# A change to a kernel

A Trainium2 kernel in raw Bass. Each change is traced through the code before it is run; then its result is given, and at the end why.

## The inputs

From the reference program:

~~~python
kernel_name = 'mk_decoder_postln_d2_seqx_r2_49fa31'
~~~

The reference program's inputs, by name, type and shape:

~~~text
x: float32 [2, 2048, 512]
ctx_1024: float32 [2, 77, 512]
L0_attn_A: float32 [512, 16, 16]
L0_attn_Bp: float32 [512, 16]
L0_attn_Cp: float32 [512, 16]
L0_attn_Dp: float32 [512]
L0_attn_Wg: float32 [512, 512]
L0_attn_bg: float32 [512]
L0_attn_gamma: float32 [512]
L0_attn_beta: float32 [512]
L0_xattn_Wk: float32 [512, 512]
L0_xattn_Wv: float32 [512, 512]
L0_xattn_bv: float32 [512]
L0_xattn_Wq: float32 [512, 512]
L0_xattn_bq: float32 [512]
L0_xattn_Wo: float32 [512, 512]
L0_xattn_bo: float32 [512]
L0_ffn_w_gate: float32 [1536, 512]
L0_ffn_w_up: float32 [1536, 512]
L0_ffn_w_down: float32 [512, 1536]
L1_attn_in_proj_w: float32 [2048, 512]
L1_attn_conv_w: float32 [1024, 1, 4]
L1_attn_conv_b: float32 [1024]
L1_attn_x_proj_w: float32 [33, 1024]
L1_attn_dt_proj_w: float32 [1024, 1]
L1_attn_dt_proj_b: float32 [1024]
L1_attn_A_log: float32 [16]
L1_attn_D: float32 [1024]
L1_attn_out_proj_w: float32 [512, 1024]
L1_attn_ln_g: float32 [1024]
L1_attn_ln_b: float32 [1024]
L1_xattn_Wq: float32 [512, 512]
L1_xattn_bq: float32 [512]
L1_xattn_Wk: float32 [512, 512]
L1_xattn_bk: float32 [512]
L1_xattn_Wv: float32 [512, 512]
L1_xattn_bv: float32 [512]
L1_xattn_Wo: float32 [512, 512]
L1_xattn_bo: float32 [512]
L1_ffn_rhs: float32 [512, 512]
~~~

## The kernel

This version passes the check below. Parts that the changes do not touch are left out, as marked.

~~~python
from contextlib import ExitStack
import numpy as np
import concourse.bass as bass
from concourse import mybir
ALU = mybir.AluOpType
ACT = mybir.ActivationFunctionType
AX = mybir.AxisListType
F32 = mybir.dt.float32
BF16 = mybir.dt.bfloat16
I16 = mybir.dt.int16
B, L, D = 2, 2048, 512
T = B * L
P = 128
# ... lines 14 to 28 left out
TB = 512
class Scope:
    def __init__(self, nc, ctx, stage):
        self.nc, self.ctx, self.stage, self.sems, self.free = nc, ctx, stage, [], {}
        ctx.callback(self.close)
    def start(self):
        nc = self.nc
        engines = [nc.gpsimd, nc.vector, nc.scalar, nc.tensor, nc.sync]
        for i, sem in enumerate(self.sems):
            engines[i % len(engines)].sem_inc(sem, 1 + self.free.get(sem.name, 0))
# ... lines 39 to 47 left out
    def sem(self, name, free=0):
        self.sems.append(self.nc.alloc_semaphore(name=f"{self.stage}_{name}"))
        if free:
            self.free[self.sems[-1].name] = free
        return self.sems[-1]
# ... lines 53 to 57 left out
def front_stage(nc, x_t, wg_t, bg, xgp, ac_pk, b_pk, dp_pk, e0, mask, ident, keep, hp_d, ctx_t, cw, ffn_w, ffn_t):
    HB = G // GB
    NS = 4
# ... lines 61 to 69 left out
    with ExitStack() as ctx:
        s = Scope(nc, ctx, "gp")
        msk, idn = keep["msk"], s.sb("idn", [P, P])
# ... lines 73 to 138 left out
        def _(sp):
# ... lines 140 to 159 left out
            for t, v in ((acin, ac_pk), (bin_, b_pk), (msk, mask), (idn, ident), (e0s, e0), (dp, dp_pk)):
# ... lines 161 to 221 left out
        def _(pe):
# ... lines 223 to 234 left out
            def turn_weights(j, o):
                n = j // 3
                pe.wait_ge(f3, 1 + n + 1)
                for k in range(4):
                    cols = slice((j % 3 * 4 + k) * P, (j % 3 * 4 + k + 1) * P)
                    last = nc.tensor.transpose(o[:, k * P:(k + 1) * P], wf[:, n % 2, cols], idn[:])
                last.then_inc(ftr, 1)
            def context_product(j, o):
# ... lines 243 to 250 left out
                elif j < 14:
# ... lines 252 to 255 left out
                elif j < 16:
# ... lines 257 to 259 left out
                elif j < 20:
# ... lines 261 to 301 left out
            nc.tensor.transpose(pg[0:G, 0, 0:P], h[:], idn[:]).then_inc(h_tr, 1)
        @block.scalar
        def _(act):
# ... lines 305 to 334 left out
            def keep_context(j, o):
# ... lines 336 to 338 left out
                elif j < 8:
                    last = nc.scalar.activation(vp[:, j - 4], o[:, 0:NC], ACT.Identity, bias=bv0[:, j - 4:j - 3])
                elif j < 12:
                    last = nc.scalar.activation(keep["k1"][:, j - 8], o[:, 0:NC], ACT.Identity, bias=bk1[:, j - 8:j - 7])
                elif j < 14:
                    last = nc.scalar.copy(keep["v1"][:, j - 12], o[0:LC])
                elif j < 16:
                    last = nc.scalar.copy(keep["vo0"][0:LC, j - 14], o[0:LC])
                elif j < 20:
# ... lines 348 to 380 left out
        def _(dve):
# ... lines 382 to 408 left out
            def turn(i, m, u):
                dve.wait_ge(p_bd[u], 1 + i * SQ + m + 1)
                if m == 0:
                    dve.wait_ge(sq[u], 1 + i * SQ)
                nc.vector.transpose(tbd[:, u].rearrange("p g n -> p (g n)"), pbd[:, u].rearrange("p g n -> p (g n)")).then_inc(t_bd[u], 1)
            def quantise(n, part):
# ... lines 415 to 419 left out
                elif part == 1:
# ... lines 421 to 424 left out
                elif part == 2:
                    dve.wait_ge(fiv, 1 + n + 1)
                    nc.vector.tensor_tensor(wb, wb, winv[:, b].unsqueeze(2).broadcast_to([P, HID // 32, 32]), ALU.mult).then_inc(f1, 1)
                elif part == 3:
# ... lines 429 to 433 left out
            for c, (i, m, u) in enumerate(STEPS):
# ... lines 435 to 438 left out
                turn(i, m, u)
# ... lines 440 to 444 left out
def ssm_stage(nc, xgp, keep, hp_d, ygp):
    HB = G // GB
    NP = HB // 2
# ... lines 448 to 450 left out
    with ExitStack() as ctx:
# ... lines 452 to 461 left out
        S = s.sb("S", [P, 2, GB, CW])
# ... lines 463 to 496 left out
        def _(pool):
# ... lines 498 to 523 left out
            for i in range(NP):
                for l in range(1, LV):
# ... lines 526 to 530 left out
                    if l == 5 and i + 1 < NP:
                        inputs(i + 1)
                if i + 1 < NP:
                    pairs(i + 1)
        @block.vector
        def _(dve):
            def turn(i):
                for u in range(2):
                    dve.wait_ge(bex[u], 1 + i + 1)
                    dve.wait_ge(vmm[u], 1 + i)
                    nc.vector.transpose(rg[:, u].rearrange("p g n -> p (g n)"), be[:, u].rearrange("p g n -> p (g n)")).then_inc(rgd[u], 1)
            turn(0)
            for i in range(NP):
# ... lines 544 to 554 left out
                if i + 1 < NP:
                    turn(i + 1)
        @block.scalar
        def _(act):
            for g in range(GB):
                act.dma_start(U[:, 1, g], xv[1, g]).then_inc(loaded[1], 16)
            for i in range(NP):
# ... lines 562 to 572 left out
            for u in range(2):
                act.wait_ge(stored[u], 1 + NP * 16 * GB)
        @block.tensor
        def _(pe):
            for i in range(NP):
# ... lines 578 to 585 left out
                for l in range(NS_):
                    for u in range(2):
# ... lines 588 to 590 left out
                        elif l < LV:
                            pe.wait_ge(bdx[u], 1 + i * (LV - 1) + l)
                        pe.wait_ge(kad[u], 1 + i * NS_ + l)
                        for g in range(GB):
                            if l == 0:
                                kv, bm, sv = sums(u)[:, g], b0[:, u, i % 2, g], evens(u)[:, g]
                            elif l < LV:
# ... lines 598 to 638 left out
def attn0_stage(nc, ygp, x_d, gamma, beta, bo, ident, keep, x2_d, ffn_t, hand):
# ... lines 640 to 645 left out
    with ExitStack() as ctx:
        s = Scope(nc, ctx, "at0")
        idn = hand["idn"]
# ... lines 649 to 691 left out
        def _(sp):
# ... lines 693 to 698 left out
            sp.dma_start(idn[:], ident).then_inc(idl, 16)
# ... lines 700 to 749 left out
        def _(pe):
            pe.wait_ge(idl, 1 + 16)
            pe.wait_ge(set_, 4)
            def turn_y(n):
                pe.wait_ge(yin[n % 2], 1 + (n // 2 + 1) * NU * 16)
                for u in range(NU):
                    pe.wait_ge(aok, 1 + max((n - 1) * NU + u + 1, 0))
                    for k in range(KD):
                        last = nc.tensor.transpose(yps[:, u, k * P:(k + 1) * P], yt[:, n % 2, u, k], idn[:])
                    last.then_inc(ytr, 1)
            def turn_x1(m):
                pe.wait_ge(res, 1 + max(m - 1, 0) * NU)
                for u in range(NU):
# ... lines 763 to 765 left out
                    for k in range(KD):
                        last = nc.tensor.transpose(big[:, u % 2, k * P:(k + 1) * P], x1[:, m % 4, u, k * P:(k + 1) * P], idn[:])
# ... lines 768 to 778 left out
            def attend(m):
                pe.wait_ge(pte, 1 + m)
                for u in range(NU):
                    pe.wait_ge(prn, 1 + m * NU + u + 1)
                    last = nc.tensor.transpose(pps[0:LC, u], pr[:, u], idn[:])
# ... lines 784 to 805 left out
            nc.tensor.transpose(sps[0:1, 0:P], am1[:], idn[:]).then_inc(amt, 1)
# ... lines 807 to 964 left out
def ffn_stage(nc, R0, downT, ffn_t, hand, x2_d, up_d, gate_d, g2_d, x3_d):
# ... lines 966 to 975 left out
    with ExitStack() as ctx:
        s = Scope(nc, ctx, "ff")
        idn, scx, R1, x = hand["idn"], hand["scx"], hand["w"], hand["x"]
# ... lines 979 to 1041 left out
        def turned(b):
            p, h = quad(b)
            return 2 * p + 2 + h // 2 if h in (1, 3) and p + 1 < QP else None
# ... lines 1045 to 1254 left out
        def _(pe):
            def transposes(n, ks):
                for k in ks:
# ... lines 1258 to 1260 left out
                    for a in range(4):
                        last = nc.tensor.transpose(ps[:, j % 2, a * P:(a + 1) * P], xb[n % 2][:, a, k * P:(k + 1) * P], idn[:])
# ... lines 1263 to 1297 left out
            def free(b, r):
                if b > 1:
                    pe.wait_ge(cb, combined(b - 1, r))
            def block_of_four(b):
# ... lines 1302 to 1313 left out
                free(b, 0)
# ... lines 1315 to 1317 left out
                if turned(b) is not None:
                    transposes(turned(b), (0, 1))
                pe.wait_ge(kc, 1 + 3 * (b - 1) + 2)
                times(BP, wsums(b, 2), xsums(b, 2), True, mp)
                free(b, 3)
# ... lines 1323 to 1325 left out
                free(b, 2)
                times(BR, quarter(b, 1, 1), xsums(b, 3), False, mr)
                if turned(b) is not None:
                    transposes(turned(b), (2, 3))
# ... lines 1330 to 1386 left out
        def _(act):
# ... lines 1388 to 1416 left out
            for b in range(1, NQB):
                keep_sum(b, "m1", 0)
                keep_sum(b, "m6", 3)
                if turned(b) is not None:
                    copy_xt(turned(b), (0, 1))
                keep_sum(b, "m7", 2)
                if turned(b) is not None:
                    copy_xt(turned(b), (2, 3))
# ... lines 1425 to 1485 left out
        def _(dve):
# ... lines 1487 to 1508 left out
            def largest(t):
                if t >= NG:
                    dve.wait_ge(ev, 1 + CL + t - NG + 1)
                elif t < CL:
# ... lines 1513 to 1536 left out
            for b in range(1, NQB):
# ... lines 1538 to 1547 left out
                if b + 1 < NQB and turned(b + 1) is not None and turned(b + 1) > 2:
                    round_x(turned(b + 1))
# ... lines 1550 to 1737 left out
NS = 16
NX = 2 * NS + 1
def inner_stage(nc, x3_d, ident, win_t, conv_w, conv_b, xp_t, dtw, dtb, a_log, sel_b, keepA, flag, u_d, dt_d, w_d, xd_d, xt_d):
    NB = T // TB
    with ExitStack() as ctx:
        s = Scope(nc, ctx, "in")
        idn = s.sb("idn", [P, P])
# ... lines 1745 to 1788 left out
        def on_dve(m, c):
            return m == NB - 1 and c % 2 == 1
        def after(m, c, pool_sem, dve_sem):
            if on_dve(m, c):
# ... lines 1793 to 1795 left out
        def _(sp):
            sp.dma_start(x[:], xr[0]).then_inc(xin, 16)
            sp.dma_start(idn[:], ident).then_inc(idl, 16)
# ... lines 1799 to 1803 left out
            for n in range(NB + 2):
# ... lines 1805 to 1823 left out
                elif l >= 0:
# ... lines 1825 to 1839 left out
        def _(pe):
            pe.wait_ge(idl, 17)
            pe.wait_ge(ones, 2)
            def transposes(n):
                pe.wait_ge(xin, 1 + n * 16 + 16)
                for k in range(KD):
                    r = n * RG + k
                    pe.wait_ge(rev, 1 + max(r - 1, 0))
                    for a in range(4):
                        last = nc.tensor.transpose(ps[:, r % 2, a * P:(a + 1) * P], x[:, a, k * P:(k + 1) * P], idn[:])
# ... lines 1850 to 1869 left out
            def join_halves(m):
                pe.wait_ge(xhe, 1 + m + 1)
                nc.tensor.matmul(px[0:NX], idn[HI:HI + NX, HI:HI + NX], xh[HI:HI + NX], start=False, stop=True, skip_group_check=True).then_inc(xdm, 1)
# ... lines 1873 to 1895 left out
            nc.tensor.transpose(ps[0:3, 0, 0:P], q3[:], idn[:]).then_inc(bt, 1)
# ... lines 1897 to 1899 left out
            nc.tensor.transpose(ps[0:1, 0, 0:P], vm[:], idn[:]).then_inc(bt, 1)
# ... lines 1901 to 1991 left out
        def _(pool):
# ... lines 1993 to 2013 left out
            for n in range(1, NB + 2):
                m, l = n - 1, n - 2
                if l >= 0:
                    for c in range(CB):
                        if not on_dve(l, c):
                            times_u(l, c)
                if m < NB:
                    cs = [c for c in range(CB) if not on_dve(m, c)]
# ... lines 2022 to 2031 left out
        def _(dve):
# ... lines 2033 to 2086 left out
            def spread_bounds():
# ... lines 2088 to 2090 left out
                nc.vector.tensor_scalar(dg[:], idn[0:3, 0:3], q1[:, 0:1], None, ALU.mult).then_inc(bd1, 1)
# ... lines 2092 to 2098 left out
                dve.wait_ge(ak, 5)
                nc.vector.tensor_tensor(vb[:, 0], vb[:, 0], vb[:, 1], ALU.max).then_inc(ak, 1)
                dve.wait_ge(nok, 6)
                nc.vector.reciprocal(slow[:], slow[:]).then_inc(nok, 1)
                dve.wait_ge(ak, 6)
                nc.vector.tensor_tensor(vb[:, 0], vb[:, 0], bd[:], ALU.add).then_inc(ak, 1)
                dve.wait_ge(ak, 7)
                nc.vector.tensor_scalar(vb[:, 0], vb[:, 0], 40.0, None, ALU.min).then_inc(bv, 1)
            def bounds():
                dve.wait_ge(nok, 7)
                dve.wait_ge(bl, 3)
                nc.vector.tensor_scalar(eb[:], vb[:, 1], 1.00001, 1e-4, ALU.mult, ALU.max).then_inc(ak, 1)
                dve.wait_ge(ak, 8)
                nc.vector.tensor_scalar(eb[:], eb[:], 10.0, None, ALU.min).then_inc(ak, 1)
                dve.wait_ge(ak, 9)
                nc.vector.scalar_tensor_tensor(out=hb_[:, 0], in0=eb[:], scalar=slow[:, 0:1], in1=um[:], op0=ALU.add, op1=ALU.mult).then_inc(ak, 1)
                nc.vector.tensor_tensor(hb_[:, 1], eb[:], um[:], ALU.mult).then_inc(ak, 1)
                dve.wait_ge(ak, 11)
                nc.vector.tensor_reduce(viol[:, 0:2], hb_[:], AX.X, ALU.max).then_inc(ak, 1)
                dve.wait_ge(ak, 12)
                nc.vector.tensor_scalar(viol[:, 0:1], viol[:, 0:1], r3[:, 2:3], 99.9, ALU.mult, ALU.is_gt).then_inc(ak, 1)
                nc.vector.tensor_scalar(viol[:, 1:2], viol[:, 1:2], r3[:, 2:3], 9.99, ALU.mult, ALU.is_gt).then_inc(ak, 1)
                nc.vector.tensor_scalar(viol[:, 2:3], fast[:], -1.999, None, ALU.is_lt).then_inc(ak, 1)
                dve.wait_ge(ak, 15)
                nc.vector.tensor_reduce(vm[:], viol[:], AX.X, ALU.max).then_inc(vt, 1)
            def softplus(m, c):
                dve.wait_ge(ex, 1 + m * CB + c + 1)
                dve.wait_ge(dst[m % 2][c], 1 + m // 2 * 16)
                dve.wait_ge(wk, 1 + (m - 2) * CB + c + 1)
                nc.vector.tensor_scalar(Wm[:, m % 2, c], E[:, c], 1.0, 1.0, ALU.mult, ALU.add).then_inc(p1v, 1)
                dve.wait_ge(*after(m, c, p1, p1v))
                nc.vector.tensor_scalar(Wm[:, m % 2, c], Wm[:, m % 2, c], 1.0, -1.0, ALU.mult, ALU.add).then_inc(w1v, 1)
                dve.wait_ge(*after(m, c, w1, w1v))
                nc.vector.tensor_tensor(E[:, c], E[:, c], Wm[:, m % 2, c], ALU.subtract).then_inc(r0v, 1)
                dve.wait_ge(*after(m, c, r0, r0v))
                dve.wait_ge(rl, 1 + m * CB + c + 1)
                nc.vector.tensor_tensor(V[:, m % 2, c], V[:, m % 2, c], E[:, c], ALU.add).then_inc(pt1v, 1)
            def times_u(l, c):
                dve.wait_ge(dtk, 1 + l * CB + c + 1)
                dve.wait_ge(uok, 1 + l * CB + c + 1)
                nc.vector.tensor_tensor(V[:, l % 2, c], Wm[:, l % 2, c], u[:, l % 2, c], ALU.mult).then_inc(wkv, 1)
            for n in range(NB):
                m, l = n - 1, n - 2
                if n == NB // B:
                    dve.wait_ge(cv, 1 + (n - 1) * CB)
                    nc.vector.memset(xi[:, n % 2, :, 0:3], 0.0).then_inc(halo, 1)
                for c in range(CB):
                    conv(n, c)
                    if l >= 0 and c == 0:
                        dts(l, (0, 1))
                        dts(l, (2, 3))
                        dts(l, (4, 5))
                    if l >= 0 and c == 1:
                        dts(l, (6, 7))
                    if m >= 0 and c in (3, 4):
                        largest_u(m, c - 3)
                    if m >= 0 and c == 5:
                        extremes(m)
            for c in range(0, CB, 2):
                dts(NB - 2, (c, c + 1))
            largest_u(NB - 1, 0)
            largest_u(NB - 1, 1)
            extremes(NB - 1)
            gather_bounds()
            softplus(NB - 1, 1)
            spread_bounds()
            softplus(NB - 1, 3)
            bounds_of_dt()
            softplus(NB - 1, 5)
            softplus(NB - 1, 7)
            for c in range(CB):
                dts(NB - 1, (c,))
                if on_dve(NB - 1, c):
                    times_u(NB - 1, c)
                if c == 3:
                    bounds()
            dve.wait_ge(bt, 3)
            nc.vector.tensor_reduce(flag[:], ps[0:1, 0, 0:P], AX.X, ALU.max).then_inc(vt, 1)
            dve.wait_ge(vt, 3)
# ... lines 2178 to 2185 stand in the diff
    CPB = NCH // B
    NU_ = NCH * CB * NS
# ... lines 2188 to 2194 stand in the diff
    with ExitStack() as ctx:
        s = Scope(nc, ctx, "sc")
        idn = s.sb("idn", [P, P])
        Bm, Cm = s.sb("Bm", [P, NS, TC]), s.sb("Cm", [P, NZ, TC])
        dt, w = s.sb("dt", [P, 2, TC]), s.sb("w", [P, 2, TC])
        X = s.sb("X", [P, RX, TC])
        Z = s.sb("Z", [P, RZ, TC])
        H = s.sb("H", [P, RH, TC])
        hT = s.sb("hT", [P, 2, TQ, P])
        cr, ct = s.sb("cr", [NS, TC]), s.sb("ct", [P, 2, TQ, NS])
        xz, wz, zo = s.sb("xz", [P, KD, TB]), s.sb("wz", [P, KD, P]), s.sb("zo", [P, TB])
        yo = s.sb("yo", [P, TC])
        hc = s.sb("hc", [P, CU])
        tmp = s.sb("tmp", [P, 1])
        fi = s.sb("fi", [1, 1], I32)
        A = s.ps("A", [P, 2, TC])
        yp = s.ps("yp", [P, TC])
        zp = s.ps("zp", [P, TB])
# ... lines 2213 to 2219 stand in the diff
        din = [s.sem(f"din{n}") for n in range(2)]
        xin, wzi = [[s.sem(f"{n}{q}") for q in range(KD)] for n in ("xin", "wzi")]
        s.start()
        block = ctx.enter_context(nc.Block())
        def place(k):
            i, c, n = k // CU, k // NS % CB, k % NS
            return i, c, n
        def on_pool(n):
            return n in ON_POOL
        def on_pe(n):
            return n in ON_PE
        def on_dve(n):
            return not (on_pool(n) or on_pe(n))
        def pooled(k):
            return k // NS * NP + sum(m < k % NS for m in ON_POOL)
        def turned(k):
            return k // NS * NE + sum(m < k % NS for m in ON_PE)
        def on_own(k):
            return k - pooled(k) - turned(k)
        def zed(k):
            return k - turned(k)
        def turned_before(k):
            at = turned(k) - 2
            return at // NE * NS + ON_PE[at % NE]
        def slot(n):
            return sorted(ON_POOL + ON_PE).index(n) % RH
        def same_slot(k):
            users = [m for m in sorted(ON_POOL + ON_PE) if slot(m) == slot(k % NS)]
            p = users.index(k % NS) - 1
            return (k // NS + p // len(users)) * NS + users[p]
        def added(k):
            j, n = divmod(k, NS)
            at = {m: (m + (LAG_PE if on_pe(m) else LAG_POOL if on_pool(m) else LAG_OWN), on_pe(m), on_pool(m)) for m in range(NS)}
            return j * NS + sum(at[m] <= at[n] for m in range(NS))
        def same_z(k):
            users = [m for m in range(NS) if not on_pe(m) and zed(m) % RZ == zed(k % NS) % RZ]
            p = users.index(k % NS) - 1
            return (k // NS + p // len(users)) * NS + users[p]
        def ci(n):
            return n - sum(m < n for m in ON_PE)
        def carried(k):
            i, _, _ = place(k)
            return i // CPB * CU + (k % CU + 1 if i % CPB == 0 else CU)
        UZ = 8
        NT = NU_ // UZ
        @block.sync
        def _(sp):
            sp.dma_start(idn[:], ident).then_inc(cst, 16)
            def load_dt_w(j):
                i, c = divmod(j, CB)
                cols = slice(i * TC, (i + 1) * TC)
                sp.dma_start(dt[:, j % 2], dt_d[c * P:(c + 1) * P, cols]).then_inc(din[j % 2], 16)
                sp.dma_start(w[:, j % 2], w_d[c * P:(c + 1) * P, cols]).then_inc(din[j % 2], 16)
            def load_b_c(i, n):
                cols = slice(i * TC, (i + 1) * TC)
                sp.dma_start(Bm[:, n], xd_d[1 + n:2 + n, cols].partition_broadcast(P)).then_inc(bb[n], 16)
                if not on_pe(n):
                    sp.dma_start(Cm[:, ci(n)], xd_d[1 + NS + n:2 + NS + n, cols].partition_broadcast(P)).then_inc(cc[ci(n)], 16)
            def load_rows(i):
                sp.dma_start(cr[:], xd_d[1 + NS:1 + 2 * NS, i * TC:(i + 1) * TC]).then_inc(crd, 16)
            def load_xz(t, q):
                sp.dma_start(xz[:, q], xt_d[q * P:(q + 1) * P, t // CB * TB:(t // CB + 1) * TB]).then_inc(xin[q], 16)
            def load_wz(t, q):
                c = t % CB
                sp.dma_start(wz[:, q], win_t[q * P:(q + 1) * P, DI + c * P:DI + (c + 1) * P]).then_inc(wzi[q], 16)
            load_dt_w(0)
            load_rows(0)
            for n in range(NS):
                load_b_c(0, n)
                if n < KD:
                    load_xz(0, n)
                    load_wz(0, n)
            load_dt_w(1)
            for k in range(NU_):
                i, c, n = place(k)
                j, t, q = k // NS, k // UZ, k % UZ - KD
                if n == 0 and j and j + 1 < NCH * CB:
                    sp.wait_ge(ex, 1 + j * NS)
                    sp.wait_ge(db, 1 + j * NS)
                    load_dt_w(j + 1)
                if n == 0 and c == CB - 2 and i + 1 < NCH:
                    sp.wait_ge(ctm, 1 + (i + 1) * TQ)
                    load_rows(i + 1)
                if c == CB - 1 and i + 1 < NCH:
                    if on_pool(n):
                        sp.wait_ge(cp, 1 + NP + pooled(k) + 1)
                    elif on_pe(n):
                        sp.wait_ge(db, 1 + k + 1)
                    else:
                        sp.wait_ge(cd, 1 + on_own(k) + 1)
                    load_b_c(i + 1, n)
                if q >= 0 and t + 1 < NT:
                    sp.wait_ge(zm, 1 + t * KD + q + 1)
                    load_wz(t + 1, q)
                    if (t + 1) % CB == 0:
                        load_xz(t + 1, q)
                if k % UZ == UZ - 1:
                    sp.wait_ge(zev, 1 + t + 1)
                    sp.dma_start(z_d[t % CB * P:(t % CB + 1) * P, t // CB * TB:(t // CB + 1) * TB], zo[:]).then_inc(zst, 16)
            sp.wait_ge(zst, 1 + NT * 16)
        @block.gpsimd
        def _(pool):
            def products(k):
                i, c, n = place(k)
                j = k // NS
                pool.wait_ge(bb[n], 1 + (i + 1) * 16)
                pool.wait_ge(din[j % 2], 1 + (j // 2 + 1) * 32)
                if k >= RX:
                    pool.wait_ge(sn, 1 + k - RX + 1)
                nc.gpsimd.tensor_tensor(X[:, k % RX], Bm[:, n], w[:, j % 2], ALU.mult).then_inc(db, 1)
            def outputs(k):
                i, _, n = place(k)
                pool.wait_ge(sn, 1 + k + 1)
                pool.wait_ge(cc[ci(n)], 1 + (i + 1) * 16)
                pool.wait_ge(mm, 1 + NS + (added(same_z(k)) if same_z(k) >= 0 else 0))
                nc.gpsimd.tensor_tensor(Z[:, zed(n) % RZ], H[:, slot(n)], Cm[:, ci(n)], ALU.mult).then_inc(cp, 1)
            for k in range(NU_):
                products(k)
                if k >= 3 and on_pool((k - 3) % NS):
                    outputs(k - 3)
        @block.scalar
        def _(act):
            def decay(k):
                _, _, n = place(k)
                j = k // NS
                act.wait_ge(din[j % 2], 1 + (j // 2 + 1) * 32)
                if k > 1 and on_dve((k - 2) % NS):
                    act.wait_ge(hcs, 9 + carried(k - 2))
                nc.scalar.activation(A[:, k % 2], dt[:, j % 2], ACT.Exp, scale=keepA[:, n:n + 1]).then_inc(ex, 1)
            def carry(k):
                i, _, n = place(k)
                if not on_dve(n):
                    act.wait_ge(sn, 1 + k + 1)
                    last = H[:, slot(n), TC - 1:TC]
                else:
                    act.wait_ge(cd, 1 + on_own(k) + 1)
                    last = A[:, k % 2, TC - 1:TC]
                if i % CPB == 0:
                    nc.scalar.copy(hc[:, k % CU:k % CU + 1], last).then_inc(hcs, 1)
            def columns(i):
                act.wait_ge(ctm, 1 + (i + 1) * TQ)
                if i > 1:
                    act.wait_ge(tc, 1 + (i - 1) * CB * NE * TQ)
# ... lines 2363 to 2374 stand in the diff
                act.wait_ge(mm, 1 + NS + (j + 1) * NS)
                act.wait_ge(yst, 1 + j * 16)
                nc.scalar.copy(yo[:], yp[:]).then_inc(yev, 1)
                act.wait_ge(yev, 1 + j + 1)
                act.dma_start(y_d[c * P:(c + 1) * P, i * TC:(i + 1) * TC], yo[:]).then_inc(yst, 16)
            def keep_z(t):
                act.wait_ge(zm, 1 + (t + 1) * KD)
                act.wait_ge(zst, 1 + t * 16)
                nc.scalar.copy(zo[:], zp[:]).then_inc(zev, 1)
            decay(0)
            decay(1)
            columns(0)
            for k in range(NU_):
                i, c, n = place(k)
                carry(k)
                if k + 2 < NU_:
# ... lines 2391 to 2400 stand in the diff
                    store(k // NS - 1)
            turn(NU_ - 2, 1)
            store(NU_ // NS - 1)
            act.wait_ge(yst, 1 + NU_ // NS * 16)
        @block.tensor
        def _(pe):
            pe.wait_ge(cst, 17)
            def rows(i, k):
                pe.wait_ge(crd, 1 + (i + 1) * 16)
                pe.wait_ge(tc, 1 + turned(k) * TQ)
                for b in range(TQ):
# ... lines 2412 to 2422 stand in the diff
                    last = nc.tensor.matmul(yp[:, b * P:(b + 1) * P], hT[:, turned(k) % 2, b], idn[:], start=False,
                                            stop=(k % NS == ON_PE[-1] and b % (TQ // 2) == TQ // 2 - 1), is_transpose=True)
                last.then_inc(mm, 1)
            def add(k):
                _, _, n = place(k)
                if on_pool(n):
                    pe.wait_ge(cp, 1 + NP + pooled(k) + 1)
                else:
                    pe.wait_ge(cd, 1 + on_own(k) + 1)
                if n == FIRST:
                    pe.wait_ge(yev, 1 + k // NS)
                for e in range(TC // TB):
                    last = nc.tensor.matmul(yp[:, e * TB:(e + 1) * TB], idn[:], Z[:, zed(n) % RZ, e * TB:(e + 1) * TB], start=(n == FIRST), stop=False)
                last.then_inc(mm, 1)
            def gate(t, q):
                pe.wait_ge(xin[q], 1 + (t // CB + 1) * 16)
                pe.wait_ge(wzi[q], 1 + (t + 1) * 16)
                if q == 0:
                    pe.wait_ge(zev, 1 + t)
                nc.tensor.matmul(zp[:], wz[:, q], xz[:, q], start=(q == 0), stop=(q == KD - 1)).then_inc(zm, 1)
# ... lines 2443 to 2452 stand in the diff
                    add(k - LAG_OWN)
                if LAG_PE <= k < NU_ + LAG_PE and on_pe((k - LAG_PE) % NS):
                    fold(k - LAG_PE)
                if LAG_POOL <= k < NU_ + LAG_POOL and on_pool((k - LAG_POOL) % NS):
                    add(k - LAG_POOL)
                if k < NU_ and k % UZ < KD:
                    gate(k // UZ, k % UZ)
        @block.vector
        def _(dve):
            nc.vector.tensor_copy(fi[:], flag[:]).then_inc(f3, 1)
            dve.wait_ge(f3, 2)
            nc.vector.sem_inc(seen)
            clips = dve.value_load(fi[0:1, 0:1], min_val=0, max_val=1)
            with dve.If(clips == 0):
                for k in range(NU_):
                    i, _, n = place(k)
                    a, h = A[:, k % 2], A[:, k % 2]
                    first = i % CPB == 0
                    dve.wait_ge(ex, 1 + k + 1)
                    dve.wait_ge(db, 1 + k + 1)
                    if not on_dve(n):
                        h, p = H[:, slot(n)], same_slot(k)
# ... lines 2475 to 2481 stand in the diff
                    nc.vector.tensor_tensor_scan(h, a, X[:, k % RX], 0.0 if first else hc[:, k % CU:k % CU + 1], ALU.mult, ALU.add).then_inc(sn, 1)
                    if on_dve(n):
                        dve.wait_ge(sn, 1 + k + 1)
                        dve.wait_ge(mm, 1 + NS + (added(same_z(k)) if same_z(k) >= 0 else 0))
                        dve.wait_ge(cc[ci(n)], 1 + (i + 1) * 16)
                        nc.vector.tensor_tensor(Z[:, zed(n) % RZ], a, Cm[:, ci(n)], ALU.mult).then_inc(cd, 1)
            with dve.If(clips == 1):
                with dve.Fori(0, B) as b:
                    for r in range(CPB):
                        with dve.Fori(0, CB) as c:
                            for n in range(NS):
                                j = (b * CPB + r) * CB + c
                                k = j * NS + n
                                a, x = A[:, n % 2], X[:, n % RX]
                                h = a if on_dve(n) else H[:, slot(n)]
                                dve.wait_ge(ex, 1 + k + 1)
                                dve.wait_ge(db, 1 + k + 1)
# ... lines 2499 to 2505 stand in the diff
                                    dve.wait_ge(hcs, 9 + b * CU + CU)
                                nc.vector.sem_inc(seen)
                                nc.vector.tensor_scalar(a, a, EXP_LOW, None, ALU.max)
                                nc.vector.tensor_scalar(x, x, 10.0, -10.0, ALU.min, ALU.max)
                                dve.drain()
                                if r == 0:
                                    nc.vector.tensor_scalar(h[:, 0:1], x[:, 0:1], 100.0, -100.0, ALU.min, ALU.max)
                                else:
                                    nc.vector.scalar_tensor_tensor(out=tmp[:], in0=a[:, 0:1], scalar=hc[:, bass.ds(c * NS + n, 1)], in1=x[:, 0:1], op0=ALU.mult, op1=ALU.add)
                                    dve.drain()
                                    nc.vector.tensor_scalar(h[:, 0:1], tmp[:], 100.0, -100.0, ALU.min, ALU.max)
                                with dve.Fori(1, TC) as t:
                                    dve.drain()
                                    nc.vector.scalar_tensor_tensor(out=tmp[:], in0=a[:, bass.ds(t, 1)], scalar=h[:, bass.ds(t - 1, 1)], in1=x[:, bass.ds(t, 1)], op0=ALU.mult, op1=ALU.add)
                                    dve.drain()
                                    nc.vector.tensor_scalar(h[:, bass.ds(t, 1)], tmp[:], 100.0, -100.0, ALU.min, ALU.max)
                                dve.drain().then_inc(sn, 1)
                                if on_dve(n):
                                    dve.wait_ge(sn, 1 + k + 1)
                                    dve.wait_ge(mm, 1 + NS + j * NS + added(same_z(n)))
                                    dve.wait_ge(cc[ci(n)], 1 + (b * CPB + r) * 16 + 16)
                                    nc.vector.sem_inc(seen)
                                    nc.vector.tensor_tensor(Z[:, zed(n) % RZ], a, Cm[:, ci(n)], ALU.mult).then_inc(cd, 1)
def outer_stage(nc, ln_g, ln_b, skip, wout_t, y_d, u_d, z_d, x3_d, x4_d, hand, ident, wq, bq, bo):
    with ExitStack() as ctx:
        s = Scope(nc, ctx, "ou")
        mean = s.sb("mean", [P, P])
        gc, bc, dc = s.sb("gc", [P, CB]), s.sb("bc", [P, CB]), s.sb("dc", [P, CB])
        wo = s.sb("wo", [P, CB, D])
        eps = s.sb("eps", [P, 1])
        y, z = s.sb("y", [P, 2, CB, TB]), s.sb("z", [P, 2, CB, TB])
        sq, u = s.sb("sq", [P, CB, TB]), s.sb("u", [P, CB, TB])
        part, join = s.sb("part", [P, 2, TB]), s.sb("join", [P, P])
        rt = s.sb("rt", [P, 1, TB])
        x, o = s.sb("x", [P, 2, NU, D]), s.sb("o", [P, NU, D])
        pm = s.ps("pm", [P, 2, TB])
        po = s.ps("po", [P, NU, D])
        su = s.ps("su", [P, 2, TB])
        nn = Norms(s, "nn")
        GR = 4
        ORDER = [k + h * CB // 2 for k in range(CB // 2) for h in range(2)]
        names = ("mp", "mc", "vp", "vc", "cst", "yin0", "yin1", "uin", "zin", "xin0", "xin1", "mm", "ctr", "sqd", "vm", "sd", "rs", "nr", "gb", "du", "gz", "om", "ook",
                 "st", "seen", "zs", "win", "ys", "qs", "mset", "yq0", "yq1", "yq2", "yq3", "fcl", "fxl")
        q = {n: s.sem(n) for n in names}
        q["res"] = s.sem("res", free=NU)
        s.start()
        block = ctx.enter_context(nc.Block())
        NB = T // TB
        yv, uv, zv = [d.rearrange("(c p) t -> p c t", p=P) for d in (y_d, u_d, z_d)]
        xr = x3_d.rearrange("(n a p) d -> n p a d", a=NU, p=P)
        xo = x4_d.rearrange("(n a p) d -> n p a d", a=NU, p=P)
        def blocks(front, pair, back):
            front(0, 0)
            for n in range(1, NB):
                pair(n, n - 1, n % 2, n + 1 < NB)
            back(NB - 1, (NB - 1) % 2)
        @block.sync
        def _(sp):
            def load_y(n, v, gated):
                sp.wait_ge(q["gz"], 1 + gated * CB)
                sp.dma_start(y[:, v], yv[:, :, n * TB:(n + 1) * TB]).then_inc(q[f"yin{v}"], 16)
            def load_u(n):
                sp.wait_ge(q["du"], 1 + n * CB)
                sp.dma_start(u[:], uv[:, :, n * TB:(n + 1) * TB]).then_inc(q["uin"], 16)
            def load_z(n, v, projected):
                sp.wait_ge(q["om"], 1 + projected * NU)
                sp.wait_ge(q["zin"], 1 + n * 16)
                sp.dma_start(z[:, v], zv[:, :, n * TB:(n + 1) * TB]).then_inc(q["zin"], 16)
            def load_x(n, v, normed):
                sp.wait_ge(q["ook"], 1 + normed * NU)
                sp.dma_start(x[:, v], xr[n]).then_inc(q[f"xin{v}"], 16)
            def store(m):
                if m:
                    sp.wait_ge(q["st"], 1 + m * 16)
                if 1 <= m <= 3:
                    sp.dma_start(hand["x"][:, m - 1], xo[m - 1]).then_inc(q["fxl"], 16)
                if m == 4:
                    sp.dma_start(hand["wq"][:], wq.rearrange("(k p) e -> p k e", p=P)).then_inc(q["fcl"], 16)
                    for t, w in ((hand["idn"], ident), (hand["bq"], bq), (hand["bo"], bo)):
# ... lines 2585 to 2793 left out
def final_stage(nc, x4_d, hand, wo_, rhs_t, keep, out_d):
# ... lines 2795 to 2798 left out
    with ExitStack() as ctx:
        s = Scope(nc, ctx, "fi")
        idn, wqs, bqs, bor, x = [hand[n] for n in ("idn", "wq", "bq", "bo", "x")]
# ... lines 2802 to 2877 left out
        def _(pe):
            def queries(n):
                pe.wait_ge(xin[n % NX_], 1 + n // NX_ * 16)
                for k in range(KD):
                    if n:
                        pe.wait_ge(pte, 1 + (n - 1) * NU * KD + 2 * KD + k + 1)
                    for a in range(NU):
                        last = nc.tensor.transpose(big[:, k, a * P:(a + 1) * P], x[:, n % NX_, a, k * P:(k + 1) * P], idn[:])
# ... lines 2886 to 2907 left out
            def turn(n, a):
                pe.wait_ge(prn, 1 + n * NU + a + 1)
                for j in range(KD):
                    if a == 3 and n + 1 < NB:
                        pe.wait_ge(qe, 1 + (n + 1) * KD + j + 1)
                    elif a:
                        pe.wait_ge(pte, 1 + n * NU * KD + (a - 1) * KD + j + 1)
                    elif n:
                        pe.wait_ge(res, 1 + (n - 1) * NU + j + 1)
                    else:
                        pe.wait_ge(qe, 1 + j + 1)
                    for h in range(HB4):
                        last = nc.tensor.transpose(big[0:LC, j, h * P:(h + 1) * P], pr[:, a, j * HB4 + h], idn[:])
                    last.then_inc(ptr, 1)
# ... lines 2922 to 2928 left out
            def weights():
                pe.wait_ge(w5, 2)
                for k in range(KD):
                    pe.wait_ge(ate, 1 + k + 1)
                    for e in range(KD):
                        nc.tensor.transpose(big[:, k, e * P:(e + 1) * P], rhs[:, e, k * P:(k + 1) * P], idn[:])
                pe.wait_ge(sub, 1 + NU * KD)
                pe.wait_ge(w4, 1 + KD)
                for e in range(KD):
                    last = nc.tensor.transpose(scp[:, 0, e * P:(e + 1) * P], rb[:, e], idn[:])
                last.then_inc(wt, 1)
                pe.wait_ge(wte, 3)
            def int8(m):
                for a in range(NU):
# ... lines 2943 to 2945 left out
                    for k in range(KD):
                        last = nc.tensor.transpose(big[:, a, k * P:(k + 1) * P], q5[:, a, k * P:(k + 1) * P], idn[:])
# ... lines 2948 to 2953 left out
            def last_int8():
                def turn_q(a):
                    pe.wait_ge(eqk, 1 + a + 1)
                    for k in range(KD):
                        last = nc.tensor.transpose(big[:, a, k * P:(k + 1) * P], q5[:, a, k * P:(k + 1) * P], idn[:])
# ... lines 2959 to 2976 left out
            for n in range(NB + 1):
# ... lines 2978 to 2982 left out
                if n < NB:
                    turn(n, 0)
                    turn(n, 1)
                    turn(n, 2)
                    if n + 1 < NB:
                        queries(n + 1)
                    turn(n, 3)
# ... lines 2990 to 2992 left out
                elif n:
# ... lines 2994 to 2997 left out
        def _(act):
# ... lines 2999 to 3009 left out
            def turned(n, a):
                act.wait_ge(pv, 1 + n * KD)
                for j in range(KD):
                    act.wait_ge(ptr, 1 + (n * NU + a) * KD + j + 1)
                    nc.scalar.copy(pt[:, j * HB4:(j + 1) * HB4, a * P:(a + 1) * P],
                                   big[0:LC, j].rearrange("p (h t) -> p h t", t=P)).then_inc(pte, 1)
# ... lines 3016 to 3042 left out
            for n in range(NB + 1):
                if n < NB:
                    for a in range(NU):
                        exps(n, a)
                    turned(n, 0)
                    turned(n, 1)
                if slots(n) and n < NB:
                    roots(n)
                if n < NB:
                    turned(n, 2)
                    if n + 1 < NB:
                        queries(n + 1)
                    turned(n, 3)
# ... lines 3056 to 3060 left out
                elif n < NB:
# ... lines 3062 to 3263 left out
def build(nc, x_d, x_t, ctx_t, w, ident, mask, e0, sel, out_d):
    with ExitStack() as ctx:
# ... lines 3266 to 3273 left out
        with ExitStack() as late:
            with ExitStack() as att:
                keep.update({n: att.enter_context(nc.sbuf_tensor("keep_" + n, sh, F32)) for n, sh in (
# ... lines 3277 to 3284 left out
                hand = {n: late.enter_context(nc.sbuf_tensor("hand_" + n, sh, F32, side="right")) for n, sh in (
                    ("idn", [P, P]), ("scx", [P, 10]), ("w", [P, 2 * KD * HID]), ("x", [P, 4, D]))}
# ... lines 3287 to 3291 left out
        last = {n: sb("fi_" + n, sh) for n, sh in (("idn", [P, P]), ("wq", [P, KD, D]), ("bq", [P, KD]), ("bo", [P, D]), ("x", [P, 3, NU, D]))}
# ... lines 3293 to 3337 left out
~~~

## The check

Each version is built for the chip and then run in the instruction-level simulator with its race detector on. The run must end, and the outputs must be finite and agree with the reference within bounds. A version can fail by a data race, a semaphore race, a deadlock, NaN or inf, wrong values, a read of memory that it has not written, or a refusal by the build. The simulator fills memory that was never written with NaN and refuses most reads of bytes that still belong to an earlier tile.

## Change 1, to the kernel above

~~~diff
--- before.py
+++ after.py
@@ -2178,8 +2178,8 @@
 I32 = mybir.dt.int32
 EXP_LOW = 2.0611536224385579e-09
 TC = 1024
-ON_POOL = (5, 11)
-ON_PE = (0, 2, 4, 6, 8, 10, 12, 14)
+ON_POOL = (6, 13)
+ON_PE = (0, 2, 3, 5, 7, 9, 10, 12, 14)
 LATE = 3
 def scan_stage(nc, keepA, flag, ident, win_t, dt_d, w_d, xd_d, xt_d, y_d, z_d):
     NCH = T // TC
@@ -2188,7 +2188,7 @@
     CU = CB * NS
     NP, NE = len(ON_POOL), len(ON_PE)
     ND, NZ = NS - NP - NE, NS - NE
-    RX, RZ, RH = 4, 4, 5
+    RX, RZ, RH = 4, 4, 6
     LAG_OWN, LAG_PE, LAG_POOL = 2, 3, 3
     TQ = TC // P
     FIRST = min(n for n in range(NS) if n not in ON_POOL + ON_PE)
@@ -2213,7 +2213,7 @@
         tp = s.ps("tp", [P, TB])
         cst, f3, ex, db, sn, cd, yev, yst, zm, zev, zst, seen, crd, ctm, ctk, tc = [
             s.sem(n) for n in ("cst", "f3", "ex", "db", "sn", "cd", "yev", "yst", "zm", "zev", "zst", "seen", "crd", "ctm", "ctk", "tc")]
-        cp, hcs, te = s.sem("cp", free=NP), s.sem("hcs", free=8), s.sem("te", free=2 * NE)
+        cp, hcs, te = s.sem("cp", free=NP), s.sem("hcs", free=8), s.sem("te", free=4 * NE)
         mm = s.sem("mm", free=NS)
         bb = [s.sem(f"bb{n}") for n in range(NS)]
         cc = [s.sem(f"cc{n}") for n in range(NS) if n not in ON_PE]
@@ -2363,12 +2363,13 @@
                 nc.scalar.copy(ct[:, i % 2].rearrange("p b n -> p (b n)"), tp[:, 0:TQ * NS]).then_inc(ctk, 1)
             def turn(k, h):
                 i, _, n = place(k)
-                act.wait_ge(te, 1 + 2 * NE + turned(k) * 2 + h + 1)
                 if turned(k) > 1:
                     act.wait_ge(mm, 1 + NS + added(turned_before(k)))
                 act.wait_ge(ctk, 1 + i + 1)
                 for b in range(TQ // 2):
                     q = h * (TQ // 2) + b
+                    if b % 2 == 0:
+                        act.wait_ge(te, 1 + 4 * NE + turned(k) * 4 + 2 * h + b // 2 + 1)
                     nc.scalar.activation(hT[:, turned(k) % 2, q], tp[:, b * P:(b + 1) * P], ACT.Copy, scale=ct[:, i % 2, q, n:n + 1]).then_inc(tc, 1)
             def store(j):
                 i, c = divmod(j, CB)
@@ -2391,10 +2392,10 @@
                     decay(k + 2)
                 if k % UZ == KD:
                     keep_z(k // UZ)
+                if on_pe((k - 2) % NS) and k > 1:
+                    turn(k - 2, 1)
                 if on_pe((k - 1) % NS) and k > 0:
                     turn(k - 1, 0)
-                if on_pe((k - 2) % NS) and k > 1:
-                    turn(k - 2, 1)
                 if n == 0 and c == CB - 1 and i + 1 < NCH:
                     columns(i + 1)
                 if n == LATE - 1 and k >= NS:
@@ -2412,11 +2413,13 @@
                     nc.tensor.transpose(tp[:, b * NS:(b + 1) * NS], cr[:, b * P:(b + 1) * P], idn[0:NS, 0:NS]).then_inc(ctm, 1)
             def turn(k, h):
                 pe.wait_ge(sn, 1 + k + 1)
-                pe.wait_ge(tc, 1 + turned(k) * TQ + h * (TQ // 2))
                 pe.wait_ge(ctk, 1 + min(NCH, 1 + (k + NS) // CU))
-                for b in range(TQ // 2):
-                    last = nc.tensor.transpose(tp[:, b * P:(b + 1) * P], H[:, slot(k % NS), h * TB + b * P:h * TB + (b + 1) * P], idn[:])
-                last.then_inc(te, 1)
+                for e in range(2):
+                    if turned(k) + h:
+                        pe.wait_ge(tc, 1 + turned(k) * TQ + h * (TQ // 2) + 2 * e - 2)
+                    for b in range(2 * e, 2 * e + 2):
+                        last = nc.tensor.transpose(tp[:, b * P:(b + 1) * P], H[:, slot(k % NS), h * TB + b * P:h * TB + (b + 1) * P], idn[:])
+                    last.then_inc(te, 1)
             def fold(k):
                 pe.wait_ge(tc, 1 + turned(k) * TQ + TQ)
                 for b in range(TQ):
@@ -2443,10 +2446,10 @@
             rows(0, 0)
             for k in range(NU_ + LATE):
                 i, c, n = place(k)
+                if 1 < k <= NU_ + 1 and on_pe((k - 2) % NS):
+                    turn(k - 2, 1)
                 if 0 < k <= NU_ and on_pe((k - 1) % NS):
                     turn(k - 1, 0)
-                if 1 < k <= NU_ + 1 and on_pe((k - 2) % NS):
-                    turn(k - 2, 1)
                 if k < NU_ and n == 0 and c == CB - 1 and i + 1 < NCH:
                     rows(i + 1, k)
                 if LAG_OWN <= k < NU_ + LAG_OWN and on_dve((k - LAG_OWN) % NS):
@@ -2475,7 +2478,7 @@
                         if on_pool(p % NS):
                             dve.wait_ge(cp, 1 + NP + pooled(p) + 1)
                         else:
-                            dve.wait_ge(te, 1 + 2 * NE + 2 * turned(p) + 2)
+                            dve.wait_ge(te, 1 + 4 * NE + 4 * turned(p) + 4)
                         dve.wait_ge(hcs, 9 + (carried(p) if p >= 0 else 0))
                     if not first:
                         dve.wait_ge(hcs, 9 + i // CPB * CU + k % CU + 1)
@@ -2499,7 +2502,7 @@
                                 if not on_dve(n) and on_pool(same_slot(n) % NS):
                                     dve.wait_ge(cp, 1 + NP + j * NP + pooled(same_slot(n)) + 1)
                                 elif not on_dve(n):
-                                    dve.wait_ge(te, 1 + 2 * NE + j * 2 * NE + 2 * turned(same_slot(n)) + 2)
+                                    dve.wait_ge(te, 1 + 4 * NE + j * 4 * NE + 4 * turned(same_slot(n)) + 4)
                                 if r == 0:
                                     dve.wait_ge(hcs, 2 + b * CU + c * NS + n)
                                 else:
~~~

### Trace

1. Hunks in order.
- `ON_POOL` becomes (6, 13) and `ON_PE` gets nine members. This moves NP, NE, NZ, FIRST, slots, and the cp, cd, mm, te and tc counts.
- `RH` goes 5 to 6, which changes buffer H and `slot`.
- `te` free goes from 2*NE to 4*NE.
- ACT `turn`: the te wait moves inside the loop, one wait per two blocks of `tp`.
- ACT loop: `turn(k-2,1)` now precedes `turn(k-1,0)`.
- PE `turn`: two pairs, each with its own tc wait and te increment.
- PE loop: the same swap as on ACT.
- DVE: both te waits are rescaled to 4 per unit.

2. Sets and space. The DVE units are 1, 4, 8, 11 and 15, so FIRST = 1. NZ = 16-9 = 7, where it was 8. H grows by 1024*4 = 4 KiB per partition and Cm shrinks by 4 KiB, so the SBUF total is unchanged. `cc` has 7 entries and `ci` gives 0..6 for 1, 4, 6, 8, 11, 13, 15. Indices stay in bounds.

3. Z slots. zed gives 0..6, modulo 4: 0,1,2,3,0,1,2. Users are {1,11}, {4,13}, {6,15}, {8}. Does any write come before the add that reads the slot? `same_z` selects the previous user across j. For k=17 it is 11, and added(11) counts by time: the PE adds it at iteration 13. Pool and PE units share lag 3, so the tuple order in `added` never has to separate a pool unit from a PE unit at equal time. Own units come first in both places. The count holds.

4. Accumulation order in `yp`. At k=3 the PE runs add(1) with start=True, then fold(0). At k=16 it runs add(13), and at k=17 add(15), then fold(14) with stop. The next start is at k=19. No group is cleared in mid-sum.

5. H slots. The sorted members 0,2,3,5,6,7,9,10,12,13,14 get slots 0,1,2,3,4,5,0,1,2,3,4. For k=9, p=0: te >= 1+36+0+4 = 41. te starts at 1+36 = 37, and PE `turn` on unit 0 adds 2+2 = 4, giving 41. For k=7, p=-9: 1+36+4*(-9+4)+4 = 21, already met. For k=13, p=5, and for k=14, p=6, which is pooled: cp >= 1+2+0+1 = 4, the first pool output. These values agree.

6. Swapped order with adjacent PE units 2 and 3. At k=4 both engines do turn(2,1), then turn(3,0). turned(2)=1 and turned(3)=2, so the tc bases are 8+4 = 12 and 16. ACT finishes unit 2 at tc = 1+16. For unit 3 ACT also needs `mm` for fold(0), which the PE issued at k=3. Both queues agree, so there is no cycle. hT alternates by turned parity, with `turned_before` two units back, also over odd NE.

7. `rows(i+1, k)` runs at n=0, after turn(k-2,1) for n=14, and waits tc >= 1+turned(k)*8, so tp is fully read. Later `turn` waits on ctk. Is the weaker -2 wait dangerous after `columns`? Unit 0 of that j is turned at k+1 with ctk >= 1+min(NCH, 1+(k+NS)//CU), which covers that copy. This closes.

8. Pair waits in PE `turn`. `tp` is [P, 512] fp32 = 2048 bytes, one PSUM bank, on all 128 partitions. First trip, unit 0, h=0, e=0: no tc wait. Blocks 0 and 1 are written, and te goes to 38. e=0 skips its tc wait because `turned(k) + h` is 0, and e=1 is skipped by the same test. The PE therefore goes straight on to blocks 2 and 3. ACT waits te >= 1+36+0+0+0+1 = 38 and then reads `tp[:, 0:128]`. What orders that read with the writes of `tp[:, 256:512]`? ACT waits for te 39 only at b=2, and the PE waits for nothing. The columns are disjoint, but bank and quadrants are the same.

9. Second trip, h=1: e=0 waits tc >= 1+0+4+0-2 = 3, so ACT has finished only blocks 0 and 1. ACT may be reading blocks 2 and 3 while the PE writes 0 and 1. A middle unit, 7 (turned 4), h=0: e=0 waits 1+32-2 = 31, which gives the same overlap. The bytes themselves are safe, since each block's old reader is counted. The bank is not. The Trainium skill's PSUM page says a TensorE write and a ScalarE read on one bank and quadrant at the same time raise a collision, even at disjoint columns, and that the guard must be by bank. The removed lines, `pe.wait_ge(tc, 1 + turned(k) * TQ + h * (TQ // 2))` and the one te increment after four blocks, had supplied that exclusion.

10. Pool issue loop with the new 13. `for k in range(NU_)` runs `outputs(k - 3)` only when (k-3)%16 is 6 or 13. First: k=9 gives outputs(6), and k=16 gives outputs(13). Last: NU_ is a multiple of 16, so the last unit 13 is NU_-3, which needs k=NU_. The range ends at NU_-1, where k-3 = NU_-4 has n=12. Nothing follows the loop, so outputs(NU_-3) is never issued. With 11 as the last pool unit, NU_-5 was reached at k=NU_-2.

11. Who waits for it? Let J = NU_/16. cp ends at 3+(2J-1) = 2J+2. PE add(NU_-3) comes at k=NU_, since `LAG_POOL <= k < NU_ + LAG_POOL`, and waits cp >= 1+2+(2J-1)+1 = 2J+3. It is never met. fold(NU_-2) and the last add stay behind it, mm stays short, and ACT `store(NU_//NS-1)` never passes. This hang is certain on every schedule, but it lies at the end of the scan.

12. The branch clips == 1: its te wait 1+36+j*36+4*turned+4 matches the static one. For k=16, p=9, could carry(9) still be reading the slot? ex for k=16 follows carry(14) on ACT's queue, so it could not.

13. Weighing. There are two faults. The earliest is the unordered sharing of the one `tp` bank between PE and ACT, from the first turned unit on and with nothing ordering it on any schedule. The other is the missing last pool output, a certain hang at the tail. If bank conflicts are reported where they occur, the conflict comes long before the hang. If the detector compares only bytes, the hang is what shows. The check counts bank conflicts as races, so the forecast is a race first, with the hang close behind in likelihood.

Verdict before the run: it fails with a data race (chance of passing: 2 in 100).

### Result

The version failed with a data race.

~~~text
PsumBankConflict: PSUM bank conflict (core 0): Activation READ(sc_tp) and the earlier PE WRITE(sc_tp) both use PSUM bank 7, partitions 0-31, and nothing orders them: the earlier instruction is PE instruction #4447 and engine Activation is only synchronized with PE instructions through #4445.
Prior Instruction I-29127 :  PE Matmult out=[dt.float32@sc_tp_set+384:[[512, 128], [1, 128]]] in=[dt.float32@sc_idn_set:[[128, 128], [1, 128]], dt.float32@sc_H_set+384:[[6144, 128], [1, 128]]] start_tensor_calc=True stop_tensor_calc=True is_transpose=True tile_size=(128, 128) tile_position=(0, 0)  update:S[sc_te]++1
Current Instruction I-22204 : ACT Activation wait:S[sc_te]>=38 out=[dt.float32@sc_hT_set:[[2048, 128], [1, 128]]] in=[dt.float32@sc_tp_set:[[512, 128], [1, 128]], 0, dt.float32@sc_ct_set:[[256, 128], [1, 1]], 0] func=ActivationFunctionType.Copy  update:S[sc_tc]++1
~~~

## Trying a fix

Step 8: `S[sc_te]>=38` covers PE through #4445, block 1; #4447 is the `sc_tp_set+384` write, block 3, in ACT's bank 7. With all eight banks taken, PE must await every issued block's read before each pair. Step 11's missing `outputs(NU_ - 3)` is mended too.

~~~diff
--- before.py
+++ after.py
@@ -2338,4 +2338,5 @@
                 if k >= 3 and on_pool((k - 3) % NS):
                     outputs(k - 3)
+            outputs(NU_ - 3)
         @block.scalar
         def _(act):
@@ -2416,6 +2417,5 @@
                 pe.wait_ge(ctk, 1 + min(NCH, 1 + (k + NS) // CU))
                 for e in range(2):
-                    if turned(k) + h:
-                        pe.wait_ge(tc, 1 + turned(k) * TQ + h * (TQ // 2) + 2 * e - 2)
+                    pe.wait_ge(tc, 1 + turned(k) * TQ + h * (TQ // 2) + 2 * e)
                     for b in range(2 * e, 2 * e + 2):
                         last = nc.tensor.transpose(tp[:, b * P:(b + 1) * P], H[:, slot(k % NS), h * TB + b * P:h * TB + (b + 1) * P], idn[:])
~~~

Each pair is now written only after ACT has read all earlier blocks, and ACT reads it only after its `te` increment, so bank 7 alternates. The new risk is a cycle, since the PE waits inside `turn`; ACT reaches the same turns in the same order and needs only adds and folds of earlier PE iterations. The extra pool output brings `cp` to the final count. A hidden semaphore or slot fault remains possible, but the counts traced agree. Chance of passing: 87 in 100.

The patched version passed the check.

The run confirms that the patched version ends with no race reported; it was not run on a chip, and neither hunk was run alone. The patch cures both faults, keeps the new sets and the four `te` counts per unit, and gives up the overlap of PE and ACT on `tp`. The missing output was found in step 10, not "Step 11's". "needs only adds and folds of earlier PE iterations" is false: ACT's `keep_z` also waits for PE's gates, and its `columns` waits for `rows` of the same PE iteration, which, besides the load counted by `crd`, needs only the reads of turns that ACT issues before `columns`.

## Why change 1 failed

The deciding rule is in the Trainium skill's page on PSUM: accesses by two engines are to be ordered per bank and quadrant, not per address. Before the change, one `te` increment after all four transposes and one `tc` wait before them made writer and reader alternate on the bank.

A run on the chip would be harmed whenever the accesses overlap. The page measured a collision error for a TensorE write against a ScalarE read even at disjoint columns, with wrong data mostly returned to the reader.

The pool's fault has its own rule: a loop that issues work three units late must run on, or be followed by a tail, until the last such unit is issued. Otherwise its waiter never passes.

The trace in hindsight. The forecast was right, and step 8 decided it.

Step 1 is false where it says "This moves NP, NE, NZ, FIRST". `len(ON_POOL)` is 2 before and after, and the lowest DVE unit is 1 in both, so NP and FIRST stay. NE goes 8 to 9 and NZ 8 to 7.

Of the deciding counts, 3 and 31 in step 9 and 2J+2 against 2J+3 in step 11 hold on recount.

The result settles step 13's doubt whether the detector works by bank or by bytes. No run showed the hang of steps 10 and 11. It follows from the printed pool loop, and the patched version closes it by issuing `outputs(NU_ - 3)` after that loop.

To carry over. When a PE-to-ACT handover through a PSUM tile is split into finer pieces, check whether the pieces share a bank and quadrant. Waits that protect only each piece's columns do not keep a matmul write off the bank while ScalarE reads it. When the last unit of a delayed loop moves later, check that the loop still reaches it.
